# A change to a kernel

A Trainium2 kernel in raw Bass. Each change is traced through the code before it is run; then its result is given, and at the end why.

## The inputs

From the reference program:

~~~python
kernel_name = 'mk_decoder_postln_d1_seqx_r4_ef8fb2'
~~~

The reference program's inputs, by name, type and shape:

~~~text
x: float32 [16, 256, 256]
ctx_1024: float32 [16, 77, 256]
L0_attn_in_w: float32 [512, 256]
L0_attn_in_b: float32 [512]
L0_attn_conv_w: float32 [512, 1, 4]
L0_attn_conv_b: float32 [512]
L0_attn_xp_w: float32 [32, 512]
L0_attn_xp_b: float32 [32]
L0_attn_out_w: float32 [256, 16]
L0_attn_out_b: float32 [256]
L0_xattn_gamma_media: float32 [256]
L0_xattn_beta_media: float32 [256]
L0_xattn_gamma_lat: float32 [256]
L0_xattn_beta_lat: float32 [256]
L0_xattn_Wq: float32 [256, 1024]
L0_xattn_bq: float32 [1024]
L0_xattn_Wkv: float32 [256, 2048]
L0_xattn_bkv: float32 [2048]
L0_xattn_Wo: float32 [1024, 256]
L0_xattn_bo: float32 [256]
L0_ffn_expert_embeddings: float32 [8, 256]
L0_ffn_first_linear: float32 [8, 512, 256]
L0_ffn_second_linear: float32 [8, 256, 512]
~~~

## The kernel

This version passes the check below. Parts that the changes do not touch are left out, as marked.

~~~python
from contextlib import ExitStack
import numpy as np
import concourse.bass as bass
from concourse import mybir
F32 = mybir.dt.float32
F32R = mybir.dt.float32r
U32 = mybir.dt.uint32
ALU = mybir.AluOpType
ACT = mybir.ActivationFunctionType
AX = mybir.AxisListType
P = 128
B, S, D = 16, 256, 256
CTX = 77
H, DH = 8, 128
INNER = H * DH
DI, NST, TAPS = 512, 16, 4
E, I = 8, 512
NTOK = B * S
CAP = NTOK // E
EPS = 1e-5
KD = D // P
NT = S // P
NC = DI // P
KEYS = S + CTX
KCOL = KEYS + KEYS % 2
KT = 3
KROWS = [P, P, CTX]
ROW = D + 4
ST = CAP // P
QSCALE = float(DH) ** -0.5
S0, T0, AVB, WOB, G0, NG = 0, 2, 3, 4, 5, 3
V_INB, V_CW, V_CB, V_BQ, V_BK, V_BV = 0, 4, 20, 24, 32, 40
V_GM, V_BM, V_GL, V_BL, V_N = 48, 50, 52, 54, 56
UNITS = [
# ... lines 35 to 43 left out
TURN_AT = [1, 2, 1, 2, 1, 2, 1, 1]
FLAT = [u for slot in UNITS for u in slot]
assert len(FLAT) % NG == 0
def need(eng, sem, value):
    if isinstance(value, int) and value <= 0:
        return
    eng.wait_ge(sem, value)
def at(b, value):
    return isinstance(b, int) and b == value
def build(nc, x, xT, ctxt, in_w, xp_w, out_w, vecs, vec16, Wq, Wkv, Wo, bo, emb, W1, W2, out):
    slots = nc.dram_tensor("slots", (E * CAP + 4 * P, ROW), F32).ap()
    accd = nc.dram_tensor("accd", (NTOK + CAP, D), F32).ap()
    top = ExitStack()
    with top:
        def sb(name, shape, dt=F32, where=top):
            return where.enter_context(nc.sbuf_tensor(name, shape, dt))
        def sem(name):
            return top.enter_context(nc.semaphore(name))
        ps = top.enter_context(nc.psum_tensor("ps", [P, 8, 512], F32))
        ident = sb("ident", [P, P])
        powm = sb("powm", [P, 4])
        raw = sb("raw", [P, 2, 1024])
        MIXER = (("hp", [P, NC, S + TAPS - 1]),
# ... lines 67 to 70 left out
        hp, cv, th, inw, xts, xs = [sb(name, shape, F32, mixer) for name, shape in MIXER]
# ... lines 72 to 79 left out
        def s1(name, shape, dt=F32):
            return sb(name, shape, dt, one)
        w_hi = s1("w_hi", [P, 4, 2048], F32R)
        w_lo = s1("w_lo", [P, 4, 2048], F32R)
# ... lines 84 to 87 left out
        v16 = s1("v16", [NST, 2])
        bor = s1("bor", [1, D])
        embt = s1("embt", [P, KD, E])
        upper = s1("upper", [P, P])
        ones = s1("ones", [P, P])
        iota8 = s1("iota8", [P, E])
        trash = s1("trash", [P, NT, 2])
        tokf = s1("tokf", [P, NT])
        cvec = s1("cvec", [P, D])
        initr = s1("initr", [P, ST, ROW])
        kv_hi = [s1(f"kv_hi{i}", [P, KD, KCOL], F32R) for i in range(2)]
        kv_lo = [s1(f"kv_lo{i}", [P, KD, KCOL], F32R) for i in range(2)]
        v_hi = s1("v_hi", [P, KT, INNER], F32R)
        v_lo = s1("v_lo", [P, KT, INNER], F32R)
        q_hi = s1("q_hi", [P, 2, 2 * S], F32R)
        q_lo = s1("q_lo", [P, 2, 2 * S], F32R)
        k_hi = s1("k_hi", [P, 2, KCOL], F32R)
        k_lo = s1("k_lo", [P, 2, KCOL], F32R)
        prob = s1("prob", [P, 2, NT, KCOL])
        pT_hi = s1("pT_hi", [P, KT, S], F32R)
        pT_lo = s1("pT_lo", [P, KT, S], F32R)
        oT_hi = s1("oT_hi", [P, 2, S], F32R)
        oT_lo = s1("oT_lo", [P, 2, S], F32R)
        nmx = s1("nmx", [P, 2, NT])
        rsum = s1("rsum", [P, 2, NT])
# ... lines 113 to 160 left out
        def s2(name, shape, dt=F32):
            return sb(name, shape, dt, two)
# ... lines 163 to 177 left out
        tku = [s2(f"tku{i}", [P, ST], U32) for i in range(2)]
        LR = 4
        LC = NTOK // (P * LR)
        fx = s2("fx", [P, 3, LR, D])
        fy = s2("fy", [P, 2, LR, D])
        f_st = s2("f_st", [P, 2, LR, 6])
        f_mv = s2("f_mv", [P, 2, LR, 2])
        f_vv = s2("f_vv", [P, 2, LR])
        f_rs = s2("f_rs", [P, 2, LR])
        f_nm = s2("f_nm", [P, 2, LR])
        two.close()
        vec_ld, inw_ld, xpr_ld, small_ld = sem("vec_ld"), sem("inw_ld"), sem("xpr_ld"), sem("small_ld")
        raw_ld = [sem("raw_ld0"), sem("raw_ld1")]
        xT_ld, x_ld, ctx_ld = sem("xT_ld"), sem("x_ld"), sem("ctx_ld")
        const_set, initr_set, init_st, zero_set = sem("const_set"), sem("initr_set"), sem("init_st"), sem("zero_set")
        w_hi_set, w_lo_set, xpw_set = sem("w_hi_set"), sem("w_lo_set"), sem("xpw_set")
        bvb_set, cvec_mm, cvec_set = sem("bvb_set"), sem("cvec_mm"), sem("cvec_set")
        passed, bq_set = sem("passed"), sem("bq_set")
        s_mm, nmx_set, exp_set, rinv_set, norm_set = (
            sem("s_mm"), sem("nmx_set"), sem("exp_set"), sem("rinv_set"), sem("norm_set"))
        t_mm, pTh_set, pTl_set, av_mm, oTh_set, oTl_set, wo_mm = (
            sem("t_mm"), sem("pTh_set"), sem("pTl_set"), sem("av_mm"), sem("oTh_set"), sem("oTl_set"), sem("wo_mm"))
        k_mm, kh_set, kl_set = sem("k_mm"), sem("kh_set"), sem("kl_set")
        q_mm, qh_set, ql_set = sem("q_mm"), sem("qh_set"), sem("ql_set")
        v_mm, vh_set, vl_set = sem("v_mm"), sem("vh_set"), sem("vl_set")
# ... lines 203 to 231 left out
        def need_apart(eng, sem, value):
            need(eng, sem, value)
            if not isinstance(value, int):
                eng.sem_inc(passed, 1)
        def freed(name, idx, b):
            return {
                "k": (kl_set, 8 * b + idx + 1), "q": (ql_set, 4 * b + idx + 1), "v": (vl_set, 6 * b + idx + 1),
                "in": (hp_set, 2 * b + idx + 1), "ctxT": (cxf_set, b + 1), "xp": (inp_set, b + 1),
                "op": (xa_set, b + 1), "ln": (lnf_set, 2 * b + 2), "x2T": (x2T_set, b + 1),
                "dots": (i8_set, 2 * b + 2), "cum": (prod_set, b + 1),
            }[name]
        def batch_of(who, b):
            return {"att": b, "nxt": b + 1, "prv": b - 1}[who]
        def units(slot, have):
            at = sum(len(u) for u in UNITS[:slot])
            return [(*u, at + n) for n, u in enumerate(UNITS[slot]) if u[2] in have]
        def before(place, b, have, had):
            for n in range(place - NG, -1, -NG):
                if FLAT[n][2] in have:
                    return freed(FLAT[n][0], FLAT[n][1], batch_of(FLAT[n][2], b))
            for n in range(len(FLAT) - NG + place % NG, -1, -NG):
                if FLAT[n][2] in had:
                    return freed(FLAT[n][0], FLAT[n][1], batch_of(FLAT[n][2], b - 1))
            return None
        def bank(place):
            return ps[:, G0 + place % NG, :]
        def bodies(eng, body):
            nxt, prv, att = {"nxt"}, {"prv"}, {"att"}
            body(-1, 1, nxt, set())
            body(0, 0, att | nxt, nxt)
            with eng.Fori(0, (B - 2) // 2) as i:
                for u in range(2):
                    body(2 * i + 1 + u, (1 + u) % 2, att | nxt | prv, att | nxt if u == 0 else att | nxt | prv)
            body(B - 1, (B - 1) % 2, att | prv, att | nxt | prv)
            body(B, B % 2, prv, att | prv)
        def ap(t):
            return t.bitcast(F32)
        xT_d = xT
        x_d = x.rearrange("(b t p) d -> b p t d", t=NT, p=P)
        acc_rows = accd[0:NTOK, :].rearrange("(b t p) d -> b p t d", t=NT, p=P)
        wq_v = Wq.rearrange("(k p) n -> k p n", p=P)
        wkv_v = Wkv.rearrange("(k p) n -> k p n", p=P)
        wo_v = Wo.rearrange("(h p) n -> p h n", p=P)
        CHUNKS = [(wo_v[:, 4 * c:4 * c + 4, :], 3, c) for c in range(2)]
        CHUNKS += [(wq_v[k], 0, k) for k in range(KD)]
        CHUNKS += [(wkv_v[k][:, 0:INNER], 1, k) for k in range(KD)]
        CHUNKS += [(wkv_v[k][:, INNER:2 * INNER], 2, k) for k in range(KD)]
        def wpart(w, which, k, lo_col, n):
            return w[:, which, 1024 * k + lo_col:1024 * k + lo_col + n]
        block = top.enter_context(nc.Block())
        @block.sync
        def _(sp):
            sp.dma_start(vec[:], vecs).then_inc(vec_ld, 16)
            sp.dma_start(inw[:], in_w).then_inc(inw_ld, 16)
            sp.dma_start(xts[:], xT_d[0]).then_inc(xT_ld, 16)
            sp.dma_start(xpr[:], xp_w).then_inc(xpr_ld, 16)
            for dst, src in ((v16, vec16), (oww, out_w), (bor, bo), (embt, emb)):
                sp.dma_start(dst[:], src).then_inc(small_ld, 16)
            sp.dma_start(cxs[:], ctxt[0]).then_inc(ctx_ld, 16)
            sp.dma_start(xs[:], x_d[0]).then_inc(x_ld, 16)
            for c, (src, _, _) in enumerate(CHUNKS):
                if c >= 2:
                    sp.wait_ge(w_lo_set, c - 1)
                dst = raw[:, c % 2, :]
                if len(src.shape) == 3:
                    dst = dst.rearrange("p (h n) -> p h n", n=D)
                sp.dma_start(dst, src).then_inc(raw_ld[c % 2], 16)
            sp.wait_ge(initr_set, 2)
            for e in range(E):
                sp.dma_start(slots[e * CAP:(e + 1) * CAP, :].rearrange("(s p) c -> p s c", p=P),
                             initr[:]).then_inc(init_st, 16)
            sp.dma_start(accd[NTOK:NTOK + CAP, :].rearrange("(s p) c -> p s c", p=P),
                         initr[:, :, 0:D]).then_inc(init_st, 16)
            def body(b, par, have, had):
                if "nxt" in have and not at(b, -1):
                    a = b + 1
                    need(sp, in_mm, 2 * a)
                    sp.dma_start(xts[:], xT_d[bass.ds(a, 1)].rearrange("o p k s -> (o p) k s")).then_inc(xT_ld, 16)
                    need(sp, cxn_set, a)
                    sp.dma_start(cxs[:], ctxt[bass.ds(a, 1)].rearrange("o p d -> (o p) d")).then_inc(ctx_ld, 16)
                    need(sp, xa_set, a)
                    sp.dma_start(xs[:], x_d[bass.ds(a, 1)].rearrange("o p t d -> (o p) t d")).then_inc(x_ld, 16)
                if at(b, 0):
                    sp.wait_ge(w_lo_set, len(CHUNKS))
                    sp.dma_start(w1r, W1[0]).then_inc(w1r_ld, 16)
                    sp.dma_start(w2r, W2[0]).then_inc(w2r_ld, 16)
                if "prv" in have:
                    c = b - 1
                    need(sp, x2_set, 2 * c + 2)
                    sp.dma_start(acc_rows[bass.ds(c, 1)].rearrange("o p t d -> (o p) t d"),
                                 xrow[:, :, 0:D]).then_inc(x2_st, 16)
            bodies(sp, body)
            sp.wait_ge(wl_set, 2)
            sp.dma_start(w1r, W1[1]).then_inc(w1r_ld, 16)
            sp.dma_start(w2r, W2[1]).then_inc(w2r_ld, 16)
            sp.wait_ge(seen_set, 2 * B)
            sp.wait_ge(rank_set, B)
# ... lines 329 to 352 left out
        def _(pe):
            def three(dst, hi1, lo1, hi2, lo2, first, last):
                pe.matmul(dst, hi1, lo2, start=first, stop=False, skip_group_check=True)
                pe.matmul(dst, lo1, hi2, start=False, stop=False, skip_group_check=True)
                return pe.matmul(dst, hi1, hi2, start=False, stop=last, skip_group_check=True)
            def scores(b, h):
                n = 8 * b + h
                need(pe, kl_set, n + 1)
                if h % 2 == 0:
                    need(pe, ql_set, 4 * b + h // 2 + 1)
                need(pe, exp_set, 2 * n)
                for t in range(NT):
                    c = (h % 2) * S + t * P
                    last = three(ps[:, S0 + t, 0:KCOL], q_hi[:, h // 2 % 2, c:c + P], q_lo[:, h // 2 % 2, c:c + P],
                                 k_hi[:, h % 2, :], k_lo[:, h % 2, :], True, True)
                last.then_inc(s_mm, 1)
# ... lines 369 to 382 left out
            def weighted(m, h, vdone):
                need(pe, pTl_set, 2 * m + 2)
                need(pe, vl_set, vdone)
                for j in range(KT):
                    r, c = KROWS[j], slice(h * DH, (h + 1) * DH)
                    last = three(ps[:, AVB, 0:S], v_hi[0:r, j, c], v_lo[0:r, j, c], pT_hi[0:r, j, :], pT_lo[0:r, j, :],
                                 j == 0, j == KT - 1)
                last.then_inc(av_mm, 1)
            def project(m, h):
                need(pe, oTl_set, m + 1)
                for t in range(NT):
                    c = slice(t * P, (t + 1) * P)
                    last = three(ps[:, WOB, t * D:(t + 1) * D], oT_hi[:, h % 2, c], oT_lo[:, h % 2, c],
                                 w_hi[:, 3, h * D:(h + 1) * D], w_lo[:, 3, h * D:(h + 1) * D],
                                 h == 0 and t == 0, h == H - 1)
                last.then_inc(wo_mm, 1)
            def unit(name, idx, bb, par, g):
# ... lines 400 to 419 left out
                                     wpart(w_hi, 2, k, half * 512, 512), wpart(w_lo, 2, k, half * 512, 512),
                                     k == 0, k == KD - 1)
                    last.then_inc(v_mm, 1)
                if name == "in":
                    need(pe, xT_ld, 16 * bb + 16)
                    for c in range(2):
                        ct = 2 * idx + c
                        for k in range(KD):
                            last = pe.matmul(g[:, c * S:(c + 1) * S], inw[:, k, ct * P:(ct + 1) * P], xts[:, k, :],
                                             start=k == 0, stop=k == KD - 1)
                    last.then_inc(in_mm, 1)
                if name == "xp":
                    need(pe, h2_set, 2 * bb + 2)
                    for ct in range(NC):
                        last = pe.matmul(g[0:80, 0:S], xpw[:, ct, :], th[:, ct, :], start=ct == 0, stop=ct == NC - 1)
                    last.then_inc(xp_mm, 1)
                if name == "op":
                    need(pe, ys_set, bb + 1)
                    for t in range(NT):
                        last = pe.matmul(g[:, t * D:(t + 1) * D], ys[:, t * P:(t + 1) * P], oww[:], start=True, stop=True)
                    last.then_inc(op_mm, 1)
                if name == "ctxT":
                    need(pe, cxn_set, bb + 1)
                    for k in range(KD):
                        last = pe.transpose(g[:, k * 80:k * 80 + CTX], cxn[:, k * P:(k + 1) * P], ident[0:CTX, 0:CTX])
                    last.then_inc(ctx_mm, 1)
                if name == "ln":
                    need(pe, lnp_set, 2 * bb + 2)
                    for k in range(KD):
                        for t in range(NT):
# ... lines 450 to 463 left out
                            last = pe.matmul(g[:, t * E:(t + 1) * E], x2T[:, k, t * P:(t + 1) * P], embt[:, k, :],
                                             start=k == 0, stop=k == KD - 1)
                    last.then_inc(dots_mm, 1)
                if name == "cum":
                    need(pe, tot_set, bb + 1)
                    need(pe, seen_set, 2 * bb + 1)
                    o = g[:, 0:NT * E]
                    pe.matmul(o, ones[:], seen[:].rearrange("p t e -> p (t e)"), start=True, stop=False)
                    pe.matmul(o, upper[:], tot[:].rearrange("p t e -> p (t e)"), start=False,
                              stop=True).then_inc(cum_mm, 1)
            pe.wait_ge(const_set, 1)
            pe.wait_ge(inw_ld, 16)
            pe.wait_ge(small_ld, 64)
            pe.wait_ge(xpw_set, 1)
            pe.wait_ge(zero_set, 1)
            def body(b, par, have, had):
                for h in range(H):
                    m = 8 * b + h - 1
                    here = "att" in have
                    prev = here if h else "prv" in have
                    prev2 = here if h > 1 else "prv" in have
                    if here:
                        scores(b, h)
                    if prev2:
                        hh = (h - 2) % H
                        bb = b if h > 1 else b - 1
                        weighted(m - 1, hh, 6 * bb + (3 if hh < 4 else 6))
                    if prev:
                        turn(m, (h - 1) % 2, (0, 1))
                    for i, (name, idx, who, place) in enumerate(units(h, have) + [(None,) * 4]):
                        if i == min(TURN_AT[h], len(units(h, have))):
                            if at(b, 0) and h == 1:
                                pe.wait_ge(cvec_set, 1)
                            if prev:
                                turn(m, (h - 1) % 2, (2,))
                        if name is None:
                            break
                        if free := before(place, b, have, had):
                            need(pe, *free)
                        if at(b, -1) and name == "k":
                            pe.wait_ge(w_lo_set, len(CHUNKS))
                        unit(name, idx, batch_of(who, b), par if who == "att" else 1 - par, bank(place))
                    if at(b, -1) and h == 1:
                        pe.wait_ge(w_lo_set, 2)
                        pe.wait_ge(bvb_set, 1)
                        bvb = th[:].rearrange("p c s -> p (c s)")
                        for g in range(H):
                            for part in (w_lo, w_hi):
                                pe.matmul(ps[:, AVB, 0:D], bvb[:, g * P:(g + 1) * P],
                                          ap(part[:, 3, g * D:(g + 1) * D]), start=g == 0 and part is w_lo, stop=False)
                        pe.matmul(ps[:, AVB, 0:D], ones[0:1, :], bor[:], start=False, stop=True).then_inc(cvec_mm, 1)
                    if prev2:
                        if h == 2:
                            need(pe, xb_set, b)
                        project(m - 1, (h - 2) % H)
            bodies(pe, body)
            def rows(e, u, loaded):
                need(pe, xsl_ld[u], loaded)
                need(pe, xtl_set, 2 * e)
                for k in range(KD):
                    for s in range(ST):
                        last = pe.transpose(ps[:, k, s * P:(s + 1) * P], xsl[u][:, s, k * P:(k + 1) * P], ident[:])
                    last.then_inc(xt_mm, 1)
            def inner(e, u):
                need(pe, xtl_set, 2 * e + 2)
                need(pe, wl_set, 2 * e + 2)
                for i in range(I // P):
                    need(pe, hl_set, 4 * e - 3 + i)
                    for k in range(KD):
                        c = slice(k * I + i * P, k * I + (i + 1) * P)
                        last = three(ps[:, 2 + i, :], w1_hi[u][:, c], w1_lo[u][:, c], xs_hi[:, k, :], xs_lo[:, k, :],
                                     k == 0, k == KD - 1)
                    last.then_inc(h_mm, 1)
# ... lines 537 to 563 left out
        def _(act):
            IDN = ACT.Identity
            def unit(name, idx, bb, par, g):
# ... lines 567 to 581 left out
                if name == "v":
# ... lines 583 to 585 left out
                    act.activation(v_hi[0:KROWS[j], j, half * 512:(half + 1) * 512], g[0:KROWS[j], :],
                                   ACT.Copy).then_inc(vh_set, 1)
                if name == "in":
                    need(act, in_mm, 2 * bb + idx + 1)
# ... lines 590 to 597 left out
                    for c in range(2):
                        ct = 2 * idx + c
                        act.activation(cv[:, ct, :], hp[:, ct, 0:S], IDN, bias=vec[:, V_CB + ct:V_CB + ct + 1],
                                       scale=vec[:, V_CW + 4 * ct:V_CW + 4 * ct + 1]).then_inc(tap_set[ct], 1)
                if name == "xp":
                    need(act, xp_mm, bb + 1)
                    act.activation(e1[:], g[0:NST, 0:S], ACT.Exp, bias=v16[:, 0:1], scale=0.5).then_inc(e1_set, 1)
                    need(act, ut_set, bb + 1)
                    act.activation(th2[:], ut[:], ACT.Tanh, scale=0.5).then_inc(th2_set, 1)
                    need(act, e1_set, bb + 1)
                    need(act, ys_set, bb)
                    act.activation(dec[:], e1[:], ACT.Exp, scale=-1.0).then_inc(dec_set, 1)
                if name == "ctxT":
                    need(act, ctx_mm, bb + 1)
# ... lines 612 to 616 left out
                if name == "ln":
                    need(act, ln_mm, bb + 1)
                    need(act, kvl_set, 3 * bb)
                    for k in range(KD):
                        act.activation(full[:, k, 0:S], g[:, k * S:(k + 1) * S], IDN,
                                       bias=vec[:, V_BL + k:V_BL + k + 1],
                                       scale=vec[:, V_GL + k:V_GL + k + 1]).then_inc(lnf_set, 1)
                if name == "x2T":
                    need(act, x2T_mm, bb + 1)
                    need(act, dots_mm, bb)
                    act.activation(x2T[:].rearrange("p k s -> p (k s)"), g, ACT.Copy).then_inc(x2T_set, 1)
                if name == "dots":
                    need(act, dd_set, bb + 1)
                    need(act, slot_set, bb)
                    act.activation(w2u[:], dd[:], ACT.Exp).then_inc(w2u_set, 1)
            def parts(e, u):
                need(act, w1r_ld, 16 * e + 16)
                need(act, h_mm, 4 * e - 4)
                act.activation(w1_hi[u][:], w1r, ACT.Copy).then_inc(wh_set, 1)
                need(act, w2r_ld, 16 * e + 16)
                need(act, o_mm, 2 * e - 2)
                act.activation(w2_hi[u][:], w2r, ACT.Copy).then_inc(wh_set, 1)
            def tanh_half(b, u):
                a = b + 1
                need(act, cv_set, 4 * a + 2 * u + 2)
                need(act, xp_mm, a)
                if at(b, -1):
                    act.wait_ge(cvec_mm, 1)
                act.activation(th[:, 2 * u:2 * u + 2, :], cv[:, 2 * u:2 * u + 2, :], ACT.Tanh,
                               scale=0.5).then_inc(th_set, 1)
            act.wait_ge(bq_set, 1)
            act.wait_ge(small_ld, 64)
            act.wait_ge(zero_set, 1)
            def body(b, par, have, had):
                for h in range(H):
                    n = 8 * b + h
                    here = "att" in have
                    prev = here if h else "prv" in have
                    prev2 = here if h > 1 else "prv" in have
                    if prev2:
                        need(act, av_mm, n - 1)
                        need(act, wo_mm, n - 3)
                        act.activation(oT_hi[:, h % 2, :], ps[:, AVB, 0:S], ACT.Copy).then_inc(oTh_set, 1)
                    if here:
                        need(act, nmx_set, n + 1)
                        need(act, t_mm, 2 * n - 2)
                        for t in range(NT):
                            act.activation(prob[:, h % 2, t, 0:KEYS], ps[:, S0 + t, 0:KEYS], ACT.Exp,
                                           bias=nmx[:, h % 2, t:t + 1],
                                           accum_out=rsum[:, h % 2, t:t + 1]).then_inc(exp_set, 1)
                    todo = units(h, have)
                    for name, idx, who, place in todo[:here]:
                        unit(name, idx, batch_of(who, b), par if who == "att" else 1 - par, bank(place))
                    if prev:
                        need(act, av_mm, n - 1)
                        need(act, t_mm, 2 * n - 1)
                        act.activation(pT_hi[:, 0:2, :].rearrange("p j s -> p (j s)"), ps[:, T0, :],
                                       ACT.Copy).then_inc(pTh_set, 1)
                        need(act, t_mm, 2 * n)
                        act.activation(pT_hi[0:CTX, 2, :], ps[0:CTX, T0 + 1, 0:S], ACT.Copy).then_inc(pTh_set, 1)
                    if h == 2 and "nxt" in have:
                        tanh_half(b, 0)
                    if at(b, -1):
                        _, which, half = CHUNKS[h]
                        need(act, raw_ld[h % 2], 16 * (h // 2 + 1))
                        act.activation(w_hi[:, which, 1024 * half:1024 * (half + 1)], raw[:, h % 2, :],
                                       ACT.Copy, scale=1.0 if which else QSCALE).then_inc(w_hi_set, 1)
                    for name, idx, who, place in todo[here:]:
                        unit(name, idx, batch_of(who, b), par if who == "att" else 1 - par, bank(place))
                    if h == 3 and "nxt" in have:
                        tanh_half(b, 1)
                    if at(b, B - 1) and h == 0:
                        act.wait_ge(xp_mm, B)
                        parts(0, 0)
            bodies(act, body)
            def xparts(e):
                for k in range(KD):
                    need(act, xt_mm, 2 * e + k + 1)
                    need(act, h_mm, 4 * e)
                    act.activation(xs_hi[:, k, :], ps[:, k, :], ACT.Copy).then_inc(xth_set, 1)
            def relu(e):
                for i in range(I // P):
                    need(act, h_mm, 4 * e + i + 1)
                    need(act, o_mm, 2 * e)
                    act.activation(h_hi[:, i, :], ps[:, 2 + i, :], ACT.Relu).then_inc(hh_set, 1)
            def result(e, u):
                need(act, wsl_set, e + 1)
                need(act, add_done, 64 * (e - 1))
                for s in range(ST):
                    if s % 2 == 0:
                        need(act, o_mm, 2 * e + s // 2 + 1)
                    act.activation(yo[u][:, s, :], ps[:, 6 + s // 2, (s % 2) * D:(s % 2 + 1) * D], ACT.Copy,
                                   scale=wsl[u][:, s:s + 1]).then_inc(yo_set, 1)
            xparts(0)
            parts(1, 1)
# ... lines 712 to 736 left out
        def _(dve):
            def minus(dst, src, hi):
                return dve.tensor_tensor(dst, src, ap(hi), ALU.subtract)
            def unit(name, idx, bb, par, g):
                if name == "k":
                    n = 8 * bb + idx
                    need(dve, kh_set, n + 1)
                    dve.scalar_tensor_tensor(out=k_lo[:, idx % 2, :], in0=g[:, 0:KCOL],
                                             scalar=vec[:, V_BK + idx:V_BK + idx + 1], in1=ap(k_hi[:, idx % 2, :]),
                                             op0=ALU.add, op1=ALU.subtract).then_inc(kl_set, 1)
                if name == "q":
                    need(dve, qh_set, 4 * bb + idx + 1)
# ... lines 749 to 760 left out
                if name == "xp":
# ... lines 762 to 765 left out
                    dve.scalar_tensor_tensor(out=gt[:], in0=th2[:], scalar=1.0, in1=ut[:], op0=ALU.add,
                                             op1=ALU.mult).then_inc(gt_set, 1)
                    need(dve, gt_set, bb + 1)
                    dve.scalar_tensor_tensor(out=inp[:], in0=gt[:], scalar=0.25, in1=g[64:64 + NST, 0:S],
                                             op0=ALU.mult, op1=ALU.mult).then_inc(inp_set, 1)
                    need(dve, dec_set, bb + 1)
                    need(dve, inp_set, bb + 1)
                    need(dve, op_mm, bb)
                    dve.tensor_tensor_scan(ys[0:NST, :], dec[:], inp[:], 0.0, ALU.mult, ALU.add).then_inc(ys_set, 1)
                if name == "op":
                    need(dve, op_mm, bb + 1)
# ... lines 777 to 785 left out
                    need(dve, amv_set, 2 * bb + 2)
                    dve.tensor_scalar(a_vv[:, 0, :], a_mv[:, :, 1], 1.0, EPS, ALU.mult, ALU.add).then_inc(avv_set, 1)
                    dve.tensor_scalar(a_vv[:, 1, :], a_mv[:, :, 1], 1.0 + EPS, EPS * EPS, ALU.mult,
                                      ALU.add).then_inc(avv_set, 1)
                if name == "dots":
# ... lines 791 to 794 left out
                    for t in range(NT):
                        need_apart(dve, m8_set, 2 * bb + t + 1)
                        dve.max_index(i8[:, t, :], m8[:, t, :], g[:, t * E:(t + 1) * E]).then_inc(i8_set, 1)
                    dve.tensor_tensor(dd[:], m8[:, :, 1], m8[:, :, 0], ALU.subtract).then_inc(dd_set, 1)
                    need(dve, i8_set, 2 * bb + 2)
                    dve.tensor_copy(idxf[:], i8[:, :, 0:2]).then_inc(idx_set, 1)
# ... lines 801 to 804 left out
                if name == "cum":
                    need(dve, cum_mm, bb + 1)
                    cum = g[:, 0:NT * E].rearrange("p (t e) -> p t e", e=E)
                    dve.tensor_tensor(prod[:].rearrange("p (t c) e -> p t c e", c=2),
                                      cum.unsqueeze(2).broadcast_to([P, NT, 2, E]), mask[:],
                                      ALU.mult).then_inc(prod_set, 1)
                    need(dve, prod_set, bb + 1)
                    dve.tensor_reduce(rank[:].rearrange("p t c -> p (t c)"), prod[:], AX.X,
                                      ALU.add).then_inc(rank_set, 1)
            def tap(a, ct, k):
                w = vec[:, V_CW + 4 * ct + k:V_CW + 4 * ct + k + 1]
                need(dve, tap_set[ct], 3 * a + k)
                op = dve.scalar_tensor_tensor(out=cv[:, ct, :], in0=hp[:, ct, k:k + S], scalar=w, in1=cv[:, ct, :],
                                              op0=ALU.mult, op1=ALU.add)
                if k < TAPS - 1:
                    op.then_inc(tap_set[ct], 1)
                else:
                    op.then_inc(cv_set, 1)
            def silu(a, u):
                need(dve, th_set, 2 * a + u + 1)
                o = (slice(None), slice(2 * u, 2 * u + 2), slice(None))
                dve.scalar_tensor_tensor(out=th[o], in0=th[o], scalar=1.0, in1=cv[o], op0=ALU.add,
                                         op1=ALU.mult).then_inc(h2_set, 1)
            dve.wait_ge(vec_ld, 16)
            dve.tensor_scalar(vec[:, V_BQ:V_BQ + H], vec[:, V_BQ:V_BQ + H], QSCALE, None, ALU.mult).then_inc(bq_set, 1)
            dve.wait_ge(xpr_ld, 16)
            dve.memset(xpw[:], 0.0).then_inc(xpw_set, 1)
            dve.wait_ge(xpw_set, 1)
            dve.tensor_copy(xpw[:, :, 0:NST], xpr[:, :, 0:NST])
            dve.tensor_copy(xpw[:, :, 32:32 + NST], xpr[:, :, NST:2 * NST])
            dve.memset(xpw[:, :, 64:80], 1.0).then_inc(xpw_set, 1)
            dve.memset(hp[:, :, 0:TAPS - 1], 0.0)
            dve.memset(ys[:], 1.0)
            for i in range(2):
                for part in (kv_hi[i], kv_lo[i]):
                    last = dve.memset(ap(part[:, :, KEYS:KCOL]), 0.0)
            last.then_inc(zero_set, 1)
            dve.wait_ge(bq_set, 1)
            dve.wait_ge(small_ld, 64)
            dve.wait_ge(const_set, 1)
            def parts(e, u):
                need(dve, wh_set, 2 * e + 1)
                minus(w1_lo[u][:], w1r, w1_hi[u][:]).then_inc(wl_set, 1)
                need(dve, wh_set, 2 * e + 2)
                minus(w2_lo[u][:], w2r, w2_hi[u][:]).then_inc(wl_set, 1)
            def context_stats(b, par):
                need(dve, ctx_ld, 16 * b + 32)
                dve.bn_stats(x_st[:], cxs[:]).then_inc(xst_set, 1)
                need_apart(dve, xst_set, b + 2)
                dve.bn_aggr(x_mv[:], x_st[:]).then_inc(xmv_set, 1)
                need(dve, xmv_set, b + 2)
                dve.tensor_scalar(x_vv[:], x_mv[:, 1:2], EPS, None, ALU.add).then_inc(xvv_set, 1)
            def context_hi(b, par):
                need(dve, cxf_set, b + 2)
                need(dve, k_mm, 8 * b)
                dve.tensor_copy(kv_hi[1 - par][:, :, S:KEYS], full[:, :, S:KEYS]).then_inc(kvh_set, 1)
            def latents(b, par):
                need(dve, ars_set, b + 2)
                need(dve, ln_mm, b + 1)
                for t in range(NT):
                    dve.tensor_scalar(lnp[:, t, :], xa[:, t, :], a_mv[:, t, 0:1], a_rs[:, 1, t:t + 1],
                                      ALU.subtract, ALU.mult).then_inc(lnp_set, 1)
            def latents_hi(b, par):
                for k in range(KD):
                    need(dve, lnf_set, 2 * b + 3 + k)
                    dve.tensor_copy(kv_hi[1 - par][:, k, 0:S], full[:, k, 0:S]).then_inc(kvh_set, 1)
            def residual(b, par):
                need(dve, wo_mm, 8 * b)
                need(dve, x1_set, b)
                dve.tensor_tensor(xb[:].rearrange("p t d -> p (t d)"), ps[:, WOB, :],
                                  x1[1 - par][:].rearrange("p t d -> p (t d)"), ALU.add).then_inc(xb_set, 1)
            def residual_stats(b, par):
                need(dve, xb_set, b)
                for t in range(NT):
                    dve.bn_stats(c_st[:, t, :], xb[:, t, :]).then_inc(cst_set, 1)
                for t in range(NT):
                    need_apart(dve, cst_set, 2 * b - 1 + t)
                    dve.bn_aggr(c_mv[:, t, :], c_st[:, t, :]).then_inc(cmv_set, 1)
                need(dve, cmv_set, 2 * b)
                dve.tensor_scalar(c_vv[:], c_mv[:, :, 1], EPS, None, ALU.add).then_inc(cvv_set, 1)
            def first_weight(b, par):
                need(dve, w2u_set, b)
                dve.tensor_scalar(den[:], w2u[:], 1.0, None, ALU.add).then_inc(den_set, 1)
                need(dve, den_set, b)
                dve.reciprocal(wgt[:, :, 0], den[:]).then_inc(w1_set, 1)
            def t_(ct, k):
                return "nxt", lambda b, par: tap(b + 1, ct, k)
            STEPS_AT = {
# ... lines 893 to 910 left out
            def steps(b, par, h, place, have):
                for who, step in STEPS_AT.get((h, place), ()):
                    if who in have:
                        step(b, par)
            def body(b, par, have, had):
                for h in range(H):
                    n = 8 * b + h
                    here = "att" in have
                    prev = here if h else "prv" in have
                    prev2 = here if h > 1 else "prv" in have
                    if here:
                        need(dve, s_mm, n + 1)
                        dve.tensor_reduce(nmx[:, h % 2, :], ps[:, S0:S0 + NT, 0:KEYS], AX.X, ALU.max,
                                          negate=True).then_inc(nmx_set, 1)
                    if prev2:
                        need(dve, oTh_set, n - 1)
                        minus(oT_lo[:, h % 2, :], ps[:, AVB, 0:S], oT_hi[:, h % 2, :]).then_inc(oTl_set, 1)
                    steps(b, par, h, "A", have)
                    if here:
                        need(dve, exp_set, 2 * n + 2)
                        dve.reciprocal(rinv[:, h % 2, :], rsum[:, h % 2, :]).then_inc(rinv_set, 1)
                    steps(b, par, h, "B", have)
                    todo = units(h, have)
                    for name, idx, who, place in todo[:here]:
                        unit(name, idx, batch_of(who, b), par if who == "att" else 1 - par, bank(place))
                    if prev:
                        need(dve, pTh_set, 2 * n - 1)
                        minus(pT_lo[:, 0:2, :].rearrange("p j s -> p (j s)"), ps[:, T0, :],
                              pT_hi[:, 0:2, :].rearrange("p j s -> p (j s)")).then_inc(pTl_set, 1)
                        need(dve, pTh_set, 2 * n)
                        minus(pT_lo[0:CTX, 2, :], ps[0:CTX, T0 + 1, 0:S], pT_hi[0:CTX, 2, :]).then_inc(pTl_set, 1)
                    if at(b, -1):
                        _, which, half = CHUNKS[h]
                        o = (slice(None), which, slice(1024 * half, 1024 * (half + 1)))
                        need(dve, w_hi_set, h + 1)
                        dve.scalar_tensor_tensor(out=w_lo[o], in0=raw[:, h % 2, :], scalar=1.0 if which else QSCALE,
                                                 in1=ap(w_hi[o]), op0=ALU.mult, op1=ALU.subtract).then_inc(w_lo_set, 1)
                    steps(b, par, h, "C", have)
                    if at(b, B) and h == 3:
                        dve.wait_ge(x2_st, 16 * (B - 1))
                        dve.wait_ge(sc_done, 64 * (B - 1))
                        dve.wait_ge(crs_set, B)
                        for t in range(NT):
                            dve.tensor_scalar(xrow[:, t, 0:D], xb[:, t, :], c_mv[:, t, 0:1], c_rs[:, t:t + 1],
                                              ALU.subtract, ALU.mult).then_inc(x2_set, 1)
                    for name, idx, who, place in todo[here:]:
                        unit(name, idx, batch_of(who, b), par if who == "att" else 1 - par, bank(place))
                    steps(b, par, h, "D", have)
                    if at(b, B - 1) and h == 0:
                        parts(0, 0)
                    if at(b, -1) and h == 0:
                        bvb = th[:].rearrange("p c (g n) -> p (c g) n", n=P)
                        dve.tensor_copy(bvb, vec[:, V_BV:V_BV + H].unsqueeze(2).broadcast_to([P, H, P])
                                        ).then_inc(bvb_set, 1)
                    if at(b, -1) and h == 1:
                        dve.wait_ge(cvec_mm, 1)
                        dve.tensor_copy(cvec[:], ps[:, AVB, 0:D]).then_inc(cvec_set, 1)
            bodies(dve, body)
            def xparts(e):
                for k in range(KD):
                    need(dve, xth_set, 2 * e + k + 1)
                    minus(xs_lo[:, k, :], ps[:, k, :], xs_hi[:, k, :]).then_inc(xtl_set, 1)
            def relu(e):
                for i in range(I // P):
                    need(dve, hh_set, 4 * e + i + 1)
                    dve.scalar_tensor_tensor(out=h_lo[:, i, :], in0=ps[:, 2 + i, :], scalar=0.0, in1=ap(h_hi[:, i, :]),
                                             op0=ALU.max, op1=ALU.subtract).then_inc(hl_set, 1)
            def weights(e, u, half):
                need(dve, xsl_ld[u], half)
                need(dve, add_done, 64 * (e - 1))
# ... lines 981 to 983 left out
                dve.scalar_tensor_tensor(out=wa[:], in0=xsl[u][:, :, D + 3], scalar=ef[:], in1=xsl[u][:, :, D + 1],
                                         op0=ALU.is_equal, op1=ALU.mult).then_inc(wab_set, 1)
                dve.scalar_tensor_tensor(out=wb[:], in0=xsl[u][:, :, D + 3], scalar=ef[:], in1=xsl[u][:, :, D + 2],
                                         op0=ALU.not_equal, op1=ALU.mult).then_inc(wab_set, 1)
                need(dve, wab_set, 2 * e + 2)
                dve.tensor_tensor(wsl[u][:], wa[:], wb[:], ALU.add).then_inc(wsl_set, 1)
                dve.tensor_scalar(ef[:], ef[:], 1.0, None, ALU.add).then_inc(ef_set, 1)
            dve.wait_ge(xsl_ld[0], 16)
            dve.memset(ef[:], 0.0).then_inc(ef_set, 1)
# ... lines 993 to 1005 left out
            for c in range(LC):
# ... lines 1007 to 1016 left out
                dve.wait_ge(fmv_set, c + 1)
                dve.tensor_scalar(f_vv[:, c % 2, :], f_mv[:, c % 2, :, 1], EPS, None, ALU.add).then_inc(fvv_set, 1)
                dve.wait_ge(frs_set, c + 1)
                dve.scalar_tensor_tensor(out=f_nm[:, c % 2, :], in0=f_mv[:, c % 2, :, 0], scalar=-1.0,
                                         in1=f_rs[:, c % 2, :], op0=ALU.mult, op1=ALU.mult).then_inc(fnm_set, 1)
        @block.gpsimd
        def _(pool):
# ... lines 1024 to 1040 left out
            STEPS = 11
            def body(b, par, have, had):
                for h in range(H):
                    n = 8 * b + h
                    if h == 1 and "nxt" in have:
# ... lines 1046 to 1050 left out
                        pool.tensor_scalar(cxn[:], cxs[:], x_mv[:, 0:1], x_rs[:], ALU.subtract,
                                           ALU.mult).then_inc(cxn_set, 1)
                    if h == 6 and "prv" in have:
                        need(pool, w1_set, b)
                        pool.tensor_tensor(wgt[:, :, 1], w2u[:], wgt[:, :, 0], ALU.mult).then_inc(route_step, 1)
                        r = 2 + STEPS * (b - 1)
                        need_apart(pool, route_step, r + 1)
                        pool.tensor_scalar(gate[:], wgt[:, :, 1], 0.0, None, ALU.is_gt).then_inc(route_step, 1)
                        need(pool, route_step, r + 2)
                        need(pool, mask_set, b)
# ... lines 1061 to 1073 left out
                    if "att" in have:
                        need_apart(pool, rinv_set, n + 1)
                        for t in range(NT):
                            pool.tensor_scalar(prob[:, h % 2, t, 0:KEYS], prob[:, h % 2, t, 0:KEYS],
                                               rinv[:, h % 2, t:t + 1], 1.0, ALU.mult, ALU.mult).then_inc(norm_set, 1)
                    if h == 2 and "prv" in have:
                        need(pool, cvv_set, b)
                        pool.tensor_tensor(c_rs[:], c_vv[:], powm[:, 0:NT], ALU.pow).then_inc(crs_set, 1)
                    if h == 3 and "prv" in have:
# ... lines 1083 to 1085 left out
                        for t in range(0 if at(b, B) else NT):
                            pool.tensor_scalar(xrow[:, t, 0:D], xb[:, t, :], c_mv[:, t, 0:1], c_rs[:, t:t + 1],
                                               ALU.subtract, ALU.mult).then_inc(x2_set, 1)
                    if "nxt" in have:
                        a = b + 1
# ... lines 1091 to 1141 left out
            def add(e, u):
                need(pool, tku_set, e + 1)
                need(pool, add_done, 64 * e)
                for s in range(ST):
                    need_apart(pool, yo_set, 4 * e + s + 1)
                    pool.indirect_dma_start(accd, bass.IndirectOffsetOnAxis(tku[u][:, s:s + 1], 0), yo[u][:, s, :],
                                            None, compute_op=ALU.add).then_inc(add_done, 16)
# ... lines 1149 to 1156 left out
def kernel(**inputs):
# ... lines 1158 to 1160 left out
    def cols(v):
        return v.reshape(-1, P).T
    def blocks(m):
        return m.reshape(-1, P, m.shape[-1]).transpose(1, 0, 2)
# ... lines 1165 to 1190 left out
    for name, a in laid.items():
        a = np.ascontiguousarray(a)
        arrays[f"in_{name}"] = a
        args[name] = nc.dram_tensor(f"in_{name}", a.shape, mybir.dt.from_np(a.dtype), kind="ExternalInput").ap()
    out = nc.dram_tensor("out_0", (NTOK, D), F32, kind="ExternalOutput").ap()
# ... lines 1196 to 1199 left out
~~~

## The check

Each version is built for the chip and then run in the instruction-level simulator with its race detector on. The run must end, and the outputs must be finite and agree with the reference within bounds. A version can fail by a data race, a semaphore race, a deadlock, NaN or inf, wrong values, a read of memory that it has not written, or a refusal by the build. The simulator fills memory that was never written with NaN and refuses most reads of bytes that still belong to an earlier tile.

## Change 1, to the kernel above

~~~diff
--- before.py
+++ after.py
@@ -97,6 +97,9 @@
         initr = s1("initr", [P, ST, ROW])
         kv_hi = [s1(f"kv_hi{i}", [P, KD, KCOL], F32R) for i in range(2)]
         kv_lo = [s1(f"kv_lo{i}", [P, KD, KCOL], F32R) for i in range(2)]
+        stage = ExitStack()
+        staging = sb("staging", [P, 6, 1024], F32, stage)
+        stage.close()
         v_hi = s1("v_hi", [P, KT, INNER], F32R)
         v_lo = s1("v_lo", [P, KT, INNER], F32R)
         q_hi = s1("q_hi", [P, 2, 2 * S], F32R)
@@ -187,7 +190,7 @@
         f_nm = s2("f_nm", [P, 2, LR])
         two.close()
         vec_ld, inw_ld, xpr_ld, small_ld = sem("vec_ld"), sem("inw_ld"), sem("xpr_ld"), sem("small_ld")
-        raw_ld = [sem("raw_ld0"), sem("raw_ld1")]
+        raw_ld = [sem(f"raw_ld{i}") for i in range(8)]
         xT_ld, x_ld, ctx_ld = sem("xT_ld"), sem("x_ld"), sem("ctx_ld")
         const_set, initr_set, init_st, zero_set = sem("const_set"), sem("initr_set"), sem("init_st"), sem("zero_set")
         w_hi_set, w_lo_set, xpw_set = sem("w_hi_set"), sem("w_lo_set"), sem("xpw_set")
@@ -276,26 +279,28 @@
         CHUNKS += [(wq_v[k], 0, k) for k in range(KD)]
         CHUNKS += [(wkv_v[k][:, 0:INNER], 1, k) for k in range(KD)]
         CHUNKS += [(wkv_v[k][:, INNER:2 * INNER], 2, k) for k in range(KD)]
+        bvb = prob[:].rearrange("p a t c -> p (a t c)")[:, 0:H * P].rearrange("p (h n) -> p h n", n=P)
+        SPLIT_AT = {0: [0], 1: [1], 2: [2], 3: [3], 4: [4], 5: [5], 6: [6, 7], 7: []}
+        def staged(c):
+            return raw[:, c, :] if c < 2 else staging[:, c - 2, :]
         def wpart(w, which, k, lo_col, n):
             return w[:, which, 1024 * k + lo_col:1024 * k + lo_col + n]
         block = top.enter_context(nc.Block())
         @block.sync
         def _(sp):
+            sp.dma_start(xts[:], xT_d[0]).then_inc(xT_ld, 16)
+            sp.dma_start(inw[:], in_w).then_inc(inw_ld, 16)
             sp.dma_start(vec[:], vecs).then_inc(vec_ld, 16)
-            sp.dma_start(inw[:], in_w).then_inc(inw_ld, 16)
-            sp.dma_start(xts[:], xT_d[0]).then_inc(xT_ld, 16)
             sp.dma_start(xpr[:], xp_w).then_inc(xpr_ld, 16)
             for dst, src in ((v16, vec16), (oww, out_w), (bor, bo), (embt, emb)):
                 sp.dma_start(dst[:], src).then_inc(small_ld, 16)
             sp.dma_start(cxs[:], ctxt[0]).then_inc(ctx_ld, 16)
             sp.dma_start(xs[:], x_d[0]).then_inc(x_ld, 16)
             for c, (src, _, _) in enumerate(CHUNKS):
-                if c >= 2:
-                    sp.wait_ge(w_lo_set, c - 1)
-                dst = raw[:, c % 2, :]
+                dst = staged(c)
                 if len(src.shape) == 3:
                     dst = dst.rearrange("p (h n) -> p h n", n=D)
-                sp.dma_start(dst, src).then_inc(raw_ld[c % 2], 16)
+                sp.dma_start(dst, src).then_inc(raw_ld[c], 16)
             sp.wait_ge(initr_set, 2)
             for e in range(E):
                 sp.dma_start(slots[e * CAP:(e + 1) * CAP, :].rearrange("(s p) c -> p s c", p=P),
@@ -313,6 +318,7 @@
                     sp.dma_start(xs[:], x_d[bass.ds(a, 1)].rearrange("o p t d -> (o p) t d")).then_inc(x_ld, 16)
                 if at(b, 0):
                     sp.wait_ge(w_lo_set, len(CHUNKS))
+                    sp.wait_ge(cvec_mm, 1)
                     sp.dma_start(w1r, W1[0]).then_inc(w1r_ld, 16)
                     sp.dma_start(w2r, W2[0]).then_inc(w2r_ld, 16)
                 if "prv" in have:
@@ -429,11 +435,15 @@
                                              start=k == 0, stop=k == KD - 1)
                     last.then_inc(in_mm, 1)
                 if name == "xp":
+                    if at(bb, 0):
+                        pe.wait_ge(xpw_set, 2)
                     need(pe, h2_set, 2 * bb + 2)
                     for ct in range(NC):
                         last = pe.matmul(g[0:80, 0:S], xpw[:, ct, :], th[:, ct, :], start=ct == 0, stop=ct == NC - 1)
                     last.then_inc(xp_mm, 1)
                 if name == "op":
+                    if at(bb, 0):
+                        pe.wait_ge(small_ld, 64)
                     need(pe, ys_set, bb + 1)
                     for t in range(NT):
                         last = pe.matmul(g[:, t * D:(t + 1) * D], ys[:, t * P:(t + 1) * P], oww[:], start=True, stop=True)
@@ -473,9 +483,6 @@
                               stop=True).then_inc(cum_mm, 1)
             pe.wait_ge(const_set, 1)
             pe.wait_ge(inw_ld, 16)
-            pe.wait_ge(small_ld, 64)
-            pe.wait_ge(xpw_set, 1)
-            pe.wait_ge(zero_set, 1)
             def body(b, par, have, had):
                 for h in range(H):
                     m = 8 * b + h - 1
@@ -501,16 +508,18 @@
                         if free := before(place, b, have, had):
                             need(pe, *free)
                         if at(b, -1) and name == "k":
-                            pe.wait_ge(w_lo_set, len(CHUNKS))
+                            pe.wait_ge(zero_set, 1)
+                        if at(b, -1) and name in "kqv":
+                            pe.wait_ge(w_lo_set, {"q": 4, "k": 6, "v": 8}[name])
                         unit(name, idx, batch_of(who, b), par if who == "att" else 1 - par, bank(place))
                     if at(b, -1) and h == 1:
-                        pe.wait_ge(w_lo_set, 2)
                         pe.wait_ge(bvb_set, 1)
-                        bvb = th[:].rearrange("p c s -> p (c s)")
+                        pe.wait_ge(small_ld, 64)
                         for g in range(H):
-                            for part in (w_lo, w_hi):
-                                pe.matmul(ps[:, AVB, 0:D], bvb[:, g * P:(g + 1) * P],
-                                          ap(part[:, 3, g * D:(g + 1) * D]), start=g == 0 and part is w_lo, stop=False)
+                            if g % 4 == 0:
+                                pe.wait_ge(raw_ld[g // 4], 16)
+                            pe.matmul(ps[:, AVB, 0:D], bvb[:, g, :], raw[:, g // 4, g % 4 * D:(g % 4 + 1) * D],
+                                      start=g == 0, stop=False)
                         pe.matmul(ps[:, AVB, 0:D], ones[0:1, :], bor[:], start=False, stop=True).then_inc(cvec_mm, 1)
                     if prev2:
                         if h == 2:
@@ -640,8 +649,6 @@
                 a = b + 1
                 need(act, cv_set, 4 * a + 2 * u + 2)
                 need(act, xp_mm, a)
-                if at(b, -1):
-                    act.wait_ge(cvec_mm, 1)
                 act.activation(th[:, 2 * u:2 * u + 2, :], cv[:, 2 * u:2 * u + 2, :], ACT.Tanh,
                                scale=0.5).then_inc(th_set, 1)
             act.wait_ge(bq_set, 1)
@@ -676,15 +683,15 @@
                         act.activation(pT_hi[0:CTX, 2, :], ps[0:CTX, T0 + 1, 0:S], ACT.Copy).then_inc(pTh_set, 1)
                     if h == 2 and "nxt" in have:
                         tanh_half(b, 0)
-                    if at(b, -1):
-                        _, which, half = CHUNKS[h]
-                        need(act, raw_ld[h % 2], 16 * (h // 2 + 1))
-                        act.activation(w_hi[:, which, 1024 * half:1024 * (half + 1)], raw[:, h % 2, :],
-                                       ACT.Copy, scale=1.0 if which else QSCALE).then_inc(w_hi_set, 1)
                     for name, idx, who, place in todo[here:]:
                         unit(name, idx, batch_of(who, b), par if who == "att" else 1 - par, bank(place))
                     if h == 3 and "nxt" in have:
                         tanh_half(b, 1)
+                    for c in SPLIT_AT[h] if at(b, -1) else ():
+                        _, which, half = CHUNKS[c]
+                        act.wait_ge(raw_ld[c], 16)
+                        act.activation(w_hi[:, which, 1024 * half:1024 * (half + 1)], staged(c),
+                                       ACT.Copy, scale=1.0 if which else QSCALE).then_inc(w_hi_set, 1)
                     if at(b, B - 1) and h == 0:
                         act.wait_ge(xp_mm, B)
                         parts(0, 0)
@@ -939,12 +946,6 @@
                               pT_hi[:, 0:2, :].rearrange("p j s -> p (j s)")).then_inc(pTl_set, 1)
                         need(dve, pTh_set, 2 * n)
                         minus(pT_lo[0:CTX, 2, :], ps[0:CTX, T0 + 1, 0:S], pT_hi[0:CTX, 2, :]).then_inc(pTl_set, 1)
-                    if at(b, -1):
-                        _, which, half = CHUNKS[h]
-                        o = (slice(None), which, slice(1024 * half, 1024 * (half + 1)))
-                        need(dve, w_hi_set, h + 1)
-                        dve.scalar_tensor_tensor(out=w_lo[o], in0=raw[:, h % 2, :], scalar=1.0 if which else QSCALE,
-                                                 in1=ap(w_hi[o]), op0=ALU.mult, op1=ALU.subtract).then_inc(w_lo_set, 1)
                     steps(b, par, h, "C", have)
                     if at(b, B) and h == 3:
                         dve.wait_ge(x2_st, 16 * (B - 1))
@@ -958,8 +959,13 @@
                     steps(b, par, h, "D", have)
                     if at(b, B - 1) and h == 0:
                         parts(0, 0)
+                    for c in SPLIT_AT[h] if at(b, -1) else ():
+                        _, which, half = CHUNKS[c]
+                        o = (slice(None), which, slice(1024 * half, 1024 * (half + 1)))
+                        dve.wait_ge(w_hi_set, c + 1)
+                        dve.scalar_tensor_tensor(out=w_lo[o], in0=staged(c), scalar=1.0 if which else QSCALE,
+                                                 in1=ap(w_hi[o]), op0=ALU.mult, op1=ALU.subtract).then_inc(w_lo_set, 1)
                     if at(b, -1) and h == 0:
-                        bvb = th[:].rearrange("p c (g n) -> p (c g) n", n=P)
                         dve.tensor_copy(bvb, vec[:, V_BV:V_BV + H].unsqueeze(2).broadcast_to([P, H, P])
                                         ).then_inc(bvb_set, 1)
                     if at(b, -1) and h == 1:
~~~

### Trace

1. Hunks in order.
   - Allocation: `staging` [P,6,1024] F32 in its own stack, closed before `v_hi`.
   - `raw_ld`: 2 semaphores become 8.
   - `bvb` becomes a view of `prob`; `SPLIT_AT` and `staged` are new.
   - SP: first loads reordered, `w_lo_set` waits between chunks dropped, one semaphore per chunk.
   - SP at b=0: extra `cvec_mm` wait before `w1r`/`w2r`.
   - PE "xp" and "op": waits on `xpw_set` 2 and `small_ld` 64 for batch 0; three start waits dropped.
   - PE "k","q","v" at b=-1: `zero_set` 1, `w_lo_set` 6/4/8.
   - PE constant vector: reads `raw` instead of `w_lo`/`w_hi`; bank AVB=3.
   - ACT: `tanh_half` loses `cvec_mm`; weight split moves to the end of slot h.
   - DVE: same move; `bvb` copy goes to `prob`.

2. Bytes of `staging`: 6*1024*4 = 24576 per partition. After the close, `v_hi` takes 3*1024*4 = 12288 and `v_lo` 12288, together 24576. Chunks 2,3,4 lie under `v_hi`, chunks 5,6,7 under `v_lo`, and `q_hi` starts just after if the space is reused as a stack. The peak does not rise, since later tensors fill the same space. Use after closing is also how `two` works.

3. Can a `v_hi` or `v_lo` write land on a chunk not yet split? `UNITS` is left out, so both placements are tested. If "v" runs at b=-1, PE does `pe.wait_ge(w_lo_set, 8)`, so all eight DVE splits are complete before `v_mm`, and ACT's `v_hi` write follows `v_mm`. ACT's own reads precede each `w_lo_set` through `w_hi_set`. If "v" runs first at b=0, the new wait is not issued. Then `scores(0,0)` needs `kl_set` 1. The waits fix where k is: the old PE wait on `w_lo_set` 8 before k needed chunk 7, split at h=7 on DVE before its units, and DVE's unit k needs the matmul; k is therefore at h=7. The new splits 6 and 7 are at the end of h=6, ahead of `k_lo` on DVE. The Trainium skill describes the Vector queue as strict FIFO, and a held or unheld stream still gives increments per instruction; the kernel's `zero_set` and `xpw_set` use the same last-instruction signal. `kl_set` 1 therefore follows `w_lo_set` 8 on DVE. Both placements are ordered.

4. Do the smaller thresholds match the chunks? CHUNKS: 0,1 Wo; 2,3 Wq; 4,5 Wk; 6,7 Wv. q needs 4, k needs 6, v needs 8. Wo is under every one of them. `name in "kqv"` for "xp", "op", "in", "ln" is False, and None breaks out earlier.

5. k at h=7 needs 6, given at the end of h=5. Before the change v had no `w_lo_set` wait of its own, and a read of unsplit weights would have failed, so it cannot precede k at b=-1; q likely does not either. All three meet splits from h≤6.

6. Slot-end splits: does DVE wait on an ACT that waits on a later DVE step? At h=2, ACT does `tanh_half(b, 0)` first, needing `cv_set` 2. Formerly the DVE split 2 stood before steps "C" while ACT's part stood after that tanh, so those taps were already earlier on DVE. At h=3, ACT's chunk 3 is now behind `tanh_half(b, 1)`, which needs `cv_set` 4. Are those taps on DVE by the end of h=3? `STEPS_AT` is left out. In a steady batch, DVE at h=4 has `need(dve, oTh_set, n - 1)` ahead of step "A", and ACT issues that increment only after `tanh_half(b,1)` at h=3. Taps placed after that wait would already hang, and step "A" of h=4 is after it. So all taps lie at or before "D" of h=3, ahead of the moved split. The same barrier shows that ACT's units of slot h use DVE work of slots up to h only. No cycle.

7. Constant-vector path at b=-1. DVE h=0: units, split 0, then `bvb`. ACT gives `w_hi_set` 1 after its h=0 units and `raw_ld[0]`. PE at h=1 waits `bvb_set` 1, `small_ld` 64, `raw_ld[0]` at g=0 and `raw_ld[1]` at g=4. DVE h=1 waits `cvec_mm` after its units and split 1. PE needs nothing from beyond DVE's h=1 units, so it proceeds.

8. Values. `prob` has 2*2*334 = 1336 columns, enough for 1024. The view [P,8,128] is contiguous, and the copy source has that shape. PE head g reads `raw[:, g // 4, g % 4 * D : ...]`: g=0 chunk 0 columns 0-255, g=3 768-1023, g=4 chunk 1 columns 0-255, g=7 768-1023. The DMA lays `raw` as (h n), n=256, so these are Wo's heads. Scale for `which`=3 was 1.0, so high plus low equalled `raw`. `start` only at g=0, bias row closes. Both operands are F32 in SBUF, output 256 columns in one bank.

9. Who overwrites what PE reads? `raw` no longer has chunk reuse. `w1r`/`w2r` definitions are left out, but SP waits `w_lo_set` 8 and `cvec_mm` 1 before writing them, covering splits and the new PE reads. For `prob`, ACT's first Exp needs `nmx_set` 1, from `s_mm` 1, from `scores(0,0)`, which PE issues after the `bvb` matmuls; matmuls complete in program order per the skill's tensor-engine page. `th` no longer holds `bvb`, so dropping `cvec_mm` from `tanh_half` leaves no stale reader. AVB: DVE's `cvec_set` is awaited by PE at b=0, h=1, ahead of the first `weighted` at h=2.

10. Dropped start waits on PE. `small_ld`: `oww` at "op" has its wait for bb=0, `bor` is waited for at h=1, and `embt` comes in "dots" later. ACT and DVE keep their own. `xpw`: wait 2 now covers the copies and the 1.0 fill, both DVE increments, the second after the first was awaited. `bb` is the integer 0 for `nxt` at b=-1. `zero_set`: padding of `kv_hi`/`kv_lo` is waited for at k; `hp` is ACT's, with its own wait; `ys` reaches PE through `ys_set`, later on DVE.

11. DMA signals. Each chunk has its own semaphore, incremented once by 16, and waiters ask for the full 16, as the skill's DMA page requires. DVE reads `staged(c)` after `w_hi_set` c+1, which follows ACT's wait. Six more semaphores are likely to fit within the 256 on the core, of which some are reserved, though the total is not printed whole.

12. Weighing. Riskiest is `staging` under `v_hi`/`v_lo`, closed by `pe.wait_ge(w_lo_set, ...)` or by `kl_set` behind the h=6 splits. Next is `bvb` in `prob`, closed by `s_mm` and `nmx_set`. Remaining doubt sits in hidden unit placement and the Pool's start lines. No fault stands; a pass is expected.

Verdict before the run: it passes the check (chance of passing: 85 in 100).

### Result

The version passed the check.

## Why change 1 passed

A near version deadlocked:

~~~text
DeadlockException: Deadlock detected!
simulate(): machine quiescent with 28 timeline(s) still parked — deadlock:
  core 0 I-3072: parked on SemWait { wait: SyncWait { sync_type: semaphore, id: 145, ant_name: Some("v_mm"), wait_mode: sem_ge_imm, wait_value: Some(1), wait_reg: None }, receive_overhead_ns: 8 }
  core 0 I-308: parked on SemWait { wait: SyncWait { sync_type: semaphore, id: 120, ant_name: Some("w_lo_set"), wait_mode: sem_ge_imm, wait_value: Some(8), wait_reg: None }, receive_overhead_ns: 12 }
[cut]
~~~

From that version to this one:

~~~diff
--- before.py
+++ after.py
@@ -281,5 +281,5 @@
         CHUNKS += [(wkv_v[k][:, INNER:2 * INNER], 2, k) for k in range(KD)]
         bvb = prob[:].rearrange("p a t c -> p (a t c)")[:, 0:H * P].rearrange("p (h n) -> p h n", n=P)
-        SPLIT_AT = {0: [0], 1: [1], 2: [2], 3: [3], 4: [4], 5: [5], 6: [6], 7: [7]}
+        SPLIT_AT = {0: [0], 1: [1], 2: [2], 3: [3], 4: [4], 5: [5], 6: [6, 7], 7: []}
         def staged(c):
             return raw[:, c, :] if c < 2 else staging[:, c - 2, :]
~~~

The easiest place to break is the last weight split before the first "v" unit. PE now waits `w_lo_set` 8 before "v" at b=-1. At b=-1 `here` is False, so ACT and DVE run every unit of a slot in `todo[here:]`, and the moved split loop follows those units. In the old code the split stood ahead of them.

`SPLIT_AT` keeps this right with `6: [6, 7], 7: []`: chunks 6 and 7 are both split at the end of slot 6, so `w_lo_set` reaches 8 without needing any slot 7 unit.

The near version had `6: [6], 7: [7]`. Its message shows one wait parked on `v_mm` 1 and one on `w_lo_set` 8. The cycle, from the code: PE holds "v" until `w_lo_set` 8. The eighth increment is the split of chunk 7, behind the slot's "v" unit on ACT and DVE. That unit waits for `v_mm` 1, which PE gives only after the held matmul. The message names no engines, so the parked `w_lo_set` wait is likely PE's, though SP waits for 8 too. The deciding rule is in the code: a queue cannot pass its own wait to reach the increment that would release it.

On a chip. No chip run of this version is shown, and a pass in the simulator leaves that open.

The trace in hindsight. The forecast was right. Step 5 decided it, with step 3: the old wait before "k" fixes "k" at h=7, "v" cannot precede it at b=-1, and all eight splits now come by the end of slot 6. Step 5 did not spell out that `7: [7]` would have hung. The unit placement rested on the left-out `UNITS`. The two runs settle it for "v": at b=-1 a unit in slot 6 or earlier would have hung this version too, so the first one is in slot 7, and the branch with "v" first at b=0 falls away. Step 6 reasoned around the left-out `STEPS_AT`; the pass shows no hang there in the simulator.

To carry over. When a producing step moves behind the units of its slot while a consumer's wait is tightened, check for each threshold that its last increment stands, on every engine that takes part, before the first unit that waits for that consumer.
